# A change to a kernel

A Trainium2 kernel in Tile for eight cores. Each change is traced through the code before it is run; then its result is given, and at the end why.

## The inputs

From the reference program:

~~~python
kernel_name = 'mk_hybrid_d1_jaxref_r8_1b6fe1'
~~~

The reference program's inputs, by name, type and shape, before any split over the cores:

~~~text
L0_attn_a_hidden_states: bfloat16 [8, 256, 256]
L0_attn_a_q_a_w: bfloat16 [192, 256]
L0_attn_a_q_a_ln_w: bfloat16 [192]
L0_attn_a_q_a_ln_b: bfloat16 [192]
L0_attn_a_q_b_w: bfloat16 [2048, 192]
L0_attn_a_q_rope_w: bfloat16 [1024, 192]
L0_attn_a_kv_a_w: bfloat16 [128, 256]
L0_attn_a_kv_a_ln_w: bfloat16 [64]
L0_attn_a_kv_a_ln_b: bfloat16 [64]
L0_attn_a_kv_b_w: bfloat16 [4096, 64]
L0_attn_a_o_w: bfloat16 [256, 2048]
L0_attn_b_W_in: bfloat16 [1024, 256]
L0_attn_b_conv_w: bfloat16 [512, 512]
L0_attn_b_W_x: bfloat16 [160, 512]
L0_attn_b_W_dt: bfloat16 [512, 128]
L0_attn_b_b_dt: bfloat16 [512]
L0_attn_b_D: bfloat16 [512]
L0_attn_b_W_out: bfloat16 [256, 512]
L0_ffn_gate_cp: bfloat16 [2033]
L0_ffn_up_cp: bfloat16 [2033]
L0_ffn_down_cp: bfloat16 [2033]
~~~

## The kernel

This version passes the check below. Parts that the changes do not touch are left out, as marked.

~~~python
import math
import ml_dtypes
import numpy as np
import concourse.bass as bass
from concourse import mybir
from concourse.masks import make_identity
F32 = mybir.dt.float32
BF = mybir.dt.bfloat16
AF = mybir.ActivationFunctionType
ALU = mybir.AluOpType
NCORES = 8
NT = 8
NS = 5
N_CP = 2033
N_SAMPLES = 262144
EPS = 1e-5
SCALE = 1.0 / math.sqrt(192.0)
ALLAX = ("core_a", "core_b", "hbm")
def input_shard_spec():
    return {
        "L0_attn_a_hidden_states": (ALLAX, None, None),
        "L0_attn_a_q_b_w": (ALLAX, None),
        "L0_attn_a_q_rope_w": (ALLAX, None),
        "L0_attn_a_kv_b_w": (ALLAX, None),
        "L0_attn_a_o_w": (None, ALLAX),
        "L0_attn_b_W_in": (None, "hbm"),
        "L0_attn_b_conv_w": (("core_a", "core_b"), None),
        "L0_attn_b_D": (("core_a", "core_b"),),
        "L0_attn_b_W_out": (ALLAX, None),
    }
def _spline_table():
# ... lines 32 to 39 left out
    taps = np.stack([np.clip(i + k - 1, 0, N_CP - 1) - (254 * core + 2 * p - 3) for k in range(4)])
    low = np.clip(taps.min(0).reshape(NCORES, 128, 2, 128).min(-1), 0, NT - NS)
    beta = np.zeros((NCORES, 128, 2, NS, 128), np.float64)
    for k in range(4):
        tap = taps[k] - low[core, p, half]
        assert tap.min() >= 0 and tap.max() < NS
        np.add.at(beta, (core, p, half, tap, col), w[k])
    mask = (low[..., None] == np.arange(4)).astype(np.float64)
    bf = ml_dtypes.bfloat16
    return beta.reshape(NCORES * 128, 2 * NS * 128).astype(bf), mask.reshape(NCORES * 128, 8).astype(bf)
def _rope_tables():
    inv = 1.0 / 10000.0 ** (np.arange(0, 64, 2, dtype=np.float32) / 64)
    fr = np.outer(np.arange(256, dtype=np.float32), inv)
    emb = np.concatenate([fr, fr], -1)
    cos, sin = np.cos(emb), np.sin(emb)
    sgn = np.concatenate([-np.ones(32), np.ones(32)])
    ssin = sin * sgn
    cq = np.concatenate([cos.T, cos.T], 0)
    sq = np.concatenate([ssin.T, ssin.T], 0)
    ck = np.concatenate([cos[:128], cos[128:]], 1)
    sk = np.concatenate([ssin[:128], ssin[128:]], 1)
    bf = ml_dtypes.bfloat16
    return np.concatenate([cq, sq], 1).astype(bf), np.concatenate([ck, sk], 1).astype(bf)
class _Op:
    def __init__(self, eng, dur, fn, deps, bank, frees, prio):
        self.eng, self.dur, self.fn, self.deps, self.bank, self.frees, self.prio = eng, dur, fn, deps, bank, frees, prio
        self.end = self.val = self.held = None
class _Plan:
    def __init__(self, banks, fill):
        self.ops, self.free, self.banks, self.fill = [], {}, {k: 0.0 for k in banks}, fill
    def op(self, eng, dur, fn, *deps, bank=False, frees=None, prio=0, ahead=0.0):
        o = _Op(eng, dur, fn, deps, bank, frees, prio)
        o.ahead = ahead
        self.ops.append(o)
        return o
    def start(self, o):
        t = self.free.get(o.eng, 0.0)
        for d in o.deps:
            if isinstance(d, tuple):
                if d[0].end is None:
                    return None
                t = max(t, d[0].end + d[1])
            else:
                t = max(t, d)
        if o.bank:
            if not self.banks:
                return None
            t = max(t, min(self.banks.values()))
        return t
    def run(self):
        while self.ops:
            _, t, _, i = min((t - o.ahead, t, o.prio, i) for i, o in enumerate(self.ops) for t in (self.start(o),) if t is not None)
            o = self.ops.pop(i)
            gap = t - self.free.get("T", 0.0)
            if o.eng == "T" and self.fill and gap > 0.3:
                idle = [k for k, f in self.banks.items() if f <= self.free.get("T", 0.0)]
                if len(idle) > 1:
                    self.fill(idle[-1], int(gap * 3.4))
            if o.bank:
                o.held = min(self.banks, key=self.banks.get)
                del self.banks[o.held]
                o.val = o.fn(o.held)
            else:
                o.val = o.fn()
            o.end = t + o.dur
            self.free[o.eng] = o.end
            if o.frees is not None:
                self.banks[o.frees.held] = o.end + 0.15
def kernel(tc, ins, outs):
    nc = tc.nc
    I = {k.replace("L0_", ""): v for k, v in ins.items()}
    out = outs[0]
    V, S, G, T = nc.vector, nc.scalar, nc.gpsimd, nc.tensor
    ENG = mybir.EngineType
    beta_np, shift_np = _spline_table()
    beta_d = nc.inline_tensor(beta_np, name="beta_tab")
    shift_d = nc.inline_tensor(shift_np, name="shift_tab")
    rq_np, rk_np = _rope_tables()
    ropeq_d = nc.inline_tensor(rq_np, name="ropeq_tab")
    ropek_d = nc.inline_tensor(rk_np, name="ropek_tab")
    zero_d = nc.inline_tensor(np.zeros((4, 15), ml_dtypes.bfloat16), name="zero_tab")
    cpd = nc.dram_tensor("cp_pad", [3 * 2048 + 15], BF)
    with tc.sbuf_pool(name="wp", bufs=1) as W, tc.sbuf_pool(name="wk", bufs=2) as K, \
            tc.psum_pool(name="ps", bufs=1) as PS, tc.manual_schedule():
        def st(shape, dt, name):
            return W.tile(shape, dt, name=name)
        def bank(i, dt=F32):
            return PS.tile([128, 512] if dt == F32 else [128, 1024], dt, name="b%d" % i, tag="b%d" % i, bufs=1)
# ... lines 128 to 130 left out
        qa = st([96, 8, 256], BF, "qa")
        vs = st([128, 256], BF, "vs")
        va = st([128, 8, 256], BF, "va")
        fs = st([128, 768], BF, "fs")
        fa = st([128, 8, 768], BF, "fa")
        bs = st([128, 384], BF, "bs")
        ba = st([128, 8, 384], BF, "ba")
        os_ = st([128, 2, 256], BF, "os")
# ... lines 139 to 148 left out
        qlb = st([96, 2], BF, "qlb")
        klw = st([128, 1], BF, "klw")
        klb = st([128, 1], BF, "klb")
        cw = st([128, 3, NT], BF, "cw")
        shift = st([128, 2, 4], BF, "shift")
# ... lines 154 to 173 left out
        make_identity(nc, ident[:])
        for m, nm in enumerate(("ffn_gate_cp", "ffn_up_cp", "ffn_down_cp")):
            G.dma_start(out=cpd[15 + 2048 * m:15 + 2048 * m + N_CP].rearrange("(o n) -> o n", o=1), in_=I[nm].rearrange("(o n) -> o n", o=1))
        G.dma_start(out=bass.AP(cpd, 0, [[2048, 4], [1, 15]]), in_=zero_d[:, :])
# ... lines 178 to 204 left out
        def rstd_pow(mv):
            ve = K.tile([128, 1], F32, name="ve")
            V.tensor_scalar(ve[:], mv[:, 1:2], EPS, None, op0=ALU.add)
            rs = K.tile([128, 1], F32, name="rs")
            G.tensor_tensor(rs[:], ve[:], mhalf[:], op=ALU.pow)
            return rs
        def rstd_sqrt(mv, n):
            sd = K.tile([128, n], F32, name="sd%d" % n)
            S.activation(sd[:], mv[:, :, 1], AF.Sqrt, bias=epst[:])
            rs = K.tile([128, n], F32, name="rq%d" % n)
            V.reciprocal(rs[:], sd[:])
            return rs
        def stats(src, dst):
            s6 = K.tile([128, 6], F32, name="s6")
            V.bn_stats(s6[:], src)
            V.bn_aggr(dst, s6[:])
        with tc.collective(replica_groups=[list(range(NCORES))],
                           shared_outs=[qa[:], va[:], fa[:], ba[:], oa[0][:], oa[1][:], ra[:]], sems=7) as cc:
            def bcast(i, dst, src):
                inc = cc.remote_dma_broadcast_einops(dst, src, remote_sem=cc.sems[i], repeat="R p f -> S p R f")
                cc.wait_inc(cc.sems[i], inc, acquire=[dst])
            def busy(n):
                pz = bank(3)
                for _ in range(n):
                    T.matmul(pz[:], lhsT=ident[:], rhs=x[:].rearrange("p b h -> p (b h)"), start=True, stop=True)
            pr = bank(4, BF)
            for c in range(2):
                for k in range(2):
                    T.transpose(pr[0:96, c * 256 + k * 128:c * 256 + k * 128 + 128], qrw[:, c * 96:c * 96 + 96], perm[:, k * 128:k * 128 + 128])
            S.activation(rs_[:].rearrange("p c f -> p (c f)"), pr[0:96, 0:512], AF.Copy)
            bcast(6, ra[:], rs_[:].rearrange("p c f -> p (c f)"))
            mvx = st([128, 2, 2], F32, "mvx")
# ... lines 237 to 242 left out
            for c in range(2):
                for h in range(2):
                    T.matmul(pa[0:96, c * 128 + h * 64:c * 128 + h * 64 + 64], lhsT=qbw[:, h, c * 96:c * 96 + 96],
                             rhs=kvbw[:, 2 * h, :], start=True, stop=True)
            S.activation(qs[:].rearrange("p c f -> p (c f)"), pa[0:96, 0:256], AF.Copy)
            bcast(0, qa[:], qs[:].rearrange("p c f -> p (c f)"))
            G.dma_start(out=klw[0:64, :], in_=I["attn_a_kv_a_ln_w"].rearrange("(p o) -> p o", o=1))
            G.dma_start(out=klb[0:64, :], in_=I["attn_a_kv_a_ln_b"].rearrange("(p o) -> p o", o=1))
            G.dma_start(out=dvec[:], in_=I["attn_b_D"].rearrange("(p o) -> p o", o=1))
            G.dma_start(out=wo[:], in_=I["attn_b_W_out"][:, :])
# ... lines 253 to 258 left out
            for hb in range(2):
                for c in range(2):
                    T.transpose(pw[:, hb * 320 + c * 96:hb * 320 + c * 96 + 96], qaw[:, c, hb * 128:hb * 128 + 128], ident[0:96, 0:96])
                T.transpose(pw[:, hb * 320 + 192:hb * 320 + 320], kvaw[:, hb * 128:hb * 128 + 128], ident[:])
            S.activation(wat[:].rearrange("p a b -> p (a b)"), pw[:, 0:640], AF.Copy)
            xt = st([128, 2, 256], BF, "xt")
            for b in range(2):
# ... lines 266 to 288 left out
            sq = K.tile([128, 2], F32, name="sdq")
# ... lines 290 to 292 left out
            sk_ = K.tile([128, 2], F32, name="sdk")
            S.activation(sk_[:], mvk[:, :, 1], AF.Sqrt, bias=epst[:])
            rq = K.tile([128, 2], F32, name="rqq")
            V.reciprocal(rq[:], sq[:])
            nmq = K.tile([128, 1], F32, name="nmq")
# ... lines 298 to 304 left out
            rk = K.tile([128, 2], F32, name="rqk")
            V.reciprocal(rk[:], sk_[:])
            nmk = K.tile([128, 2], F32, name="nmk")
            V.scalar_tensor_tensor(out=nmk[:], in0=mvk[:, :, 0], scalar=-1.0, in1=rk[:], op0=ALU.mult, op1=ALU.mult)
            for b in range(2):
                S.activation(kc[:, b, 128:192], plk[:, b * 128:b * 128 + 64], AF.Identity, scale=rk[:, b:b + 1], bias=nmk[:, b:b + 1])
            owt = st([128, 2, 256], BF, "owt")
            qt = st([96, 2, 256], BF, "qt")
            V.tensor_scalar(qt[:, 0, :], pq[0][0:96, 0:256], qlf[:, 0:1], qlf[:, 2:3], op0=ALU.mult, op1=ALU.add)
            S.activation(qt[:, 1, :], pq[1][0:96, 0:256], AF.Identity, scale=qlf[:, 1:2], bias=qlf[:, 3:4])
            S.activation(kc[:, :, 0:64], kc[:, :, 128:192], AF.Copy)
            S.activation(warm[:], ones[:], AF.Exp)
            busy(2)
# ... lines 318 to 320 left out
            k1 = K.tile([128, 2, 64], BF, name="k1")
            k2 = K.tile([128, 2, 64], BF, name="k2")
            V.tensor_tensor(k1[:], pkv[:, :, 64:128], ck, op=ALU.mult)
            V.tensor_tensor(k2[:, :, 0:32], pkv[:, :, 96:128], sk[:, :, 0:32], op=ALU.mult)
            V.tensor_tensor(k2[:, :, 32:64], pkv[:, :, 64:96], sk[:, :, 32:64], op=ALU.mult)
            V.tensor_tensor(kc[:, :, 64:128], k1[:], k2[:], op=ALU.add)
            def key_affine():
                for e in range(2):
                    h = slice(64 * e, 64 * e + 64)
                    for i, v in enumerate((klw, klb)):
                        V.tensor_copy(kle[h, 2 * e + i:2 * e + i + 1], v[0:64, :])
            dg = st([128, 2, NS, 3, 128], BF, "dg")
            cws = st([128, 2, 4, NS * 3], BF, "cws")
            cwh = st([128, 2, 2, NS * 3], BF, "cwh")
            cwb = st([128, 2, NS * 3], BF, "cwb")
            def windows():
                for hb in range(2):
                    for k in range(4):
                        G.tensor_tensor(cws[:, hb, k, :].rearrange("p (j m) -> p j m", m=3), cw[:, :, k:k + NS].rearrange("p m j -> p j m"),
                                        shift[:, hb, k:k + 1].unsqueeze(2).to_broadcast([128, NS, 3]), op=ALU.mult)
                G.tensor_tensor(cwh[:], cws[:, :, 0:2, :], cws[:, :, 2:4, :], op=ALU.add)
                G.tensor_tensor(cwb[:], cwh[:, :, 0, :], cwh[:, :, 1, :], op=ALU.add)
            def diagonals(hb):
                G.affine_select(out=dg[:, hb, :, :, :].rearrange("p j m r -> p (j m) r"),
                                in_=cwb[:, hb, :].unsqueeze(2).to_broadcast([128, NS * 3, 128]),
                                compare_op=ALU.is_equal, fill=0.0, base=0, pattern=[[0, NS * 3], [-1, 128]], channel_multiplier=1)
            windows()
            diagonals(0)
            kt = st([128, 2, 256], BF, "kt")
            def keys(plan):
                def tr(k):
                    pk = bank(k, BF)
                    for e in range(2):
                        for b in range(2):
                            T.transpose(pk[:, e * 256 + b * 128:e * 256 + b * 128 + 128], kc[:, b, e * 64:e * 64 + 128], ident[:])
                    return pk
                a = plan.op("V", 0.28, key_affine, 0.7, prio=-0.5)
                t = plan.op("T", 0.27, tr, 0.9, bank=True, prio=0)
                e0 = plan.op("V", 0.32, lambda: V.tensor_scalar(kt[:, 0, :], t.val[:, 0:256], kle[:, 0:1], kle[:, 1:2], op0=ALU.mult, op1=ALU.add),
                             (t, 0.2), (a, 0.1), prio=0)
                e1 = plan.op("S", 0.45, lambda: S.activation(kt[:, 1, :], t.val[:, 256:512], AF.Identity, scale=kle[:, 2:3], bias=kle[:, 3:4]),
                             (t, 0.2), (a, 0.1), (e0, -1.0), frees=t, prio=0)
                plan.op("V", 0.14, lambda: [V.tensor_copy(v[64:128, :], v[0:64, :]) for v in (klw, klb)], (a, 2.5), prio=3)
                return e0, e1
            def prep_v(plan):
                def tr(k):
                    pr2 = bank(k, BF)
                    for h in range(2):
                        for c in range(2):
                            T.transpose(pr2[:, h * 256 + c * 128:h * 256 + c * 128 + 128], ow[:, c, h * 128:h * 128 + 128], ident[:])
                    return pr2
                def mm(k):
                    pv = bank(k)
                    for h in range(2):
                        T.matmul(pv[h * 64:h * 64 + 64, 0:256], lhsT=kvbw[:, 2 * h + 1, :], rhs=owt[:, h, :], start=True, stop=True)
                    return pv
                t = plan.op("T", 0.27, tr, 1.5, bank=True, prio=3)
                e = plan.op("S", 0.48, lambda: S.activation(owt[:].rearrange("p a b -> p (a b)"), t.val[:, 0:512], AF.Copy), (t, 0.2), frees=t, prio=3)
                m = plan.op("T", 0.27, mm, (e, 0.17), bank=True, prio=3)
                e = plan.op("S", 0.27, lambda: S.activation(vs[:], m.val[:, 0:256], AF.Copy), (m, 0.2), frees=m, prio=3)
                return plan.op("G", 0.4, lambda: bcast(1, va[:], vs[:]), (e, 0.1), prio=3)
            cvd = st([128, 512], BF, "cvd")
            def cvd_mul():
                V.tensor_scalar(cvd[:], cvw[:], dvec[:, 0:1], None, op0=ALU.mult)
            cvt = st([128, 4, 128], BF, "cvt")
            def prep_b(plan):
                def tr(k_):
                    pc = bank(k_, BF)
                    for k in range(4):
                        T.transpose(pc[:, k * 128:k * 128 + 128], cvd[:, k * 128:k * 128 + 128], ident[:])
                    T.transpose(pc[:, 512:640], wiz[:], ident[:])
                    for k in range(4):
                        T.transpose(pc[:, 640 + k * 32:640 + k * 32 + 32], wo[:, k * 128:k * 128 + 128], ident[0:32, 0:32])
                    return pc
                def mm(k_):
                    pm = bank(k_)
                    for k in range(4):
                        T.matmul(pm[:, 0:128], lhsT=wix[:, k, :], rhs=cvt[:, k, :], start=(k == 0), stop=(k == 3))
                    return pm
                v = plan.op("V", 0.27, cvd_mul, 8.0, prio=20)
                t = plan.op("T", 0.67, tr, (v, 0.12), 13.0, bank=True, prio=20)
                c = plan.op("S", 0.48, lambda: S.activation(cvt[:].rearrange("p a b -> p (a b)"), t.val[:, 0:512], AF.Copy), (t, 0.2), prio=20)
                e = plan.op("S", 0.27, lambda: S.activation(bs[:, 128:384], t.val[:, 512:768], AF.Copy), (c, 0.0), frees=t, prio=20)
                m = plan.op("T", 0.27, mm, (c, 0.17), bank=True, prio=20)
                e = plan.op("S", 0.16, lambda: S.activation(bs[:, 0:128], m.val[:, 0:128], AF.Copy), (m, 0.2), (e, 0.0), frees=m, prio=20)
                plan.op("G", 0.4, lambda: bcast(3, ba[:], bs[:]), (e, 0.1), prio=20)
            def prep_f(plan):
                pf = [None, None]
                def mm(hb, js):
                    if js[0] == 0:
                        pf[hb] = bank((7, 1)[hb])
                    for j in js:
                        T.matmul(pf[hb][:, 0:384], lhsT=beta[:, hb, j, :], rhs=dg[:, hb, j, :, :].rearrange("p m r -> p (m r)"),
                                 start=(j == 0), stop=(j == NS - 1))
                def evac(hb):
                    S.activation(fs[:, hb * 384:hb * 384 + 256], pf[hb][:, 0:256], AF.Copy)
                    S.activation(fs[:, hb * 384 + 256:hb * 384 + 384].rearrange("p (q d) -> p q d", q=4),
                                 pf[hb][:, 256:384].rearrange("p (d q) -> p q d", q=4), AF.Copy)
                g = plan.op("G", 1.85, lambda: diagonals(1), prio=6)
                ends = []
                for hb in range(2):
                    m = plan.op("T", 0.4, lambda hb=hb: mm(hb, (0, 1)), (g, 0.1) if hb else 4.0, prio=10)
                    m = plan.op("T", 0.6, lambda hb=hb: mm(hb, (2, 3, 4)), (m, 0.0), prio=10)
                    ends.append(plan.op("S", 0.43, lambda hb=hb: evac(hb), (m, 0.2), prio=10))
                plan.op("G", 0.4, lambda: bcast(2, fa[:], fs[:]), *[(e, 0.1) for e in ends], prio=10)
                return ends
            qav = qa[:].rearrange("p r (c f) -> p r c f", c=2)
            rav = ra[:].rearrange("p r (c f) -> p r c f", c=2)
            qe = st([128, 8, 256], BF, "qe")
            qo = st([128, 8, 256], BF, "qo")
            ctxT = st([128, 8, 256], BF, "ctxT")
            rcs = st([128, 32], F32, "rcs")
            cosb = ropeq[:, 0:256].unsqueeze(1).to_broadcast([128, 2, 256])
            sinb = ropeq[:, 256:512].unsqueeze(1).to_broadcast([128, 2, 256])
            v2 = lambda t: t.rearrange("p (u s) -> p u s", u=2)
            def queries(plan, d):
                g2 = slice(2 * d, 2 * d + 2)
                pr = 2 * d - 1.5
                at = (0.0, 0.0, 2.0, 4.0)[d]
                def mm(b, k):
                    p_ = bank(b)
                    for u in range(2):
                        for c in range(2):
                            T.matmul(p_[:, u * 256:u * 256 + 256],
                                     lhsT=(qav[:, 2 * d + u, c, :], rav[:, 2 * d + u, c, 0:128], rav[:, 2 * d + u, c, 128:256])[k], rhs=qt[:, c, :],
                                     start=(c == 0), stop=(c == 1))
                    return p_
                def mult(k, src):
                    t_ = K.tile([128, 2, 256], BF, name="t%d" % k, bufs=4)
                    V.tensor_tensor(t_[:], v2(src[:]), (cosb, sinb)[k - 1], op=ALU.mult)
                    return t_
                def copy():
                    raw = K.tile([128, 512], BF, name="raw")
                    V.tensor_copy(raw[:], m1.val[:])
                    return raw
                def swap():
                    rot = K.tile([128, 512], BF, name="rot")
                    for k in range(4):
                        nc.sync.dma_start(out=rot[k * 32:k * 32 + 32, :], in_=c1.val[(k ^ 1) * 32:(k ^ 1) * 32 + 32, :])
                    return rot
                def add(e):
                    h = slice(64 * e, 64 * e + 64)
                    eng.tensor_tensor((qo, qe)[e][h, g2, :], t1.val[h], t2.val[h], op=ALU.add)
                m1 = plan.op("T", 0.5, lambda b: mm(b, 1), at, bank=True, prio=pr)
                if d < 2:
                    t1 = plan.op("V", 0.6, lambda: mult(1, m1.val), (m1, 0.18), frees=m1, prio=pr)
                    m2 = plan.op("T", 0.5, lambda b: mm(b, 2), (m1, 0.0), bank=True, prio=pr)
                    t2 = plan.op("V", 0.6, lambda: mult(2, m2.val), (m2, 0.18), frees=m2, prio=pr)
                else:
                    c1 = plan.op("V", 0.6, copy, (m1, 0.18), frees=m1, prio=pr)
                    s1 = plan.op("SP", 2.2, swap, (c1, 0.1), prio=pr)
                    t1 = plan.op("V", 0.34, lambda: mult(1, c1.val), (c1, 0.13), prio=pr)
                    t2 = plan.op("V", 0.34, lambda: mult(2, s1.val), (s1, 2.0), prio=pr)
                m0 = plan.op("T", 0.5, lambda b: mm(b, 0), at, (m1, 0.0), bank=True, prio=pr)
                a0 = plan.op("S", 0.48, lambda: S.activation(qe[0:64, g2, :], v2(m0.val[0:64, :]), AF.Copy), (m0, 0.2), prio=pr)
                a1 = plan.op("S", 0.48, lambda: S.activation(qo[64:128, g2, :], v2(m0.val[64:128, :]), AF.Copy), (a0, 0.0), frees=m0, prio=pr)
                eng, name, dur = (V, "V", 0.34) if d == 0 else (G, "G", 1.1)
                e1 = plan.op(name, dur, lambda: add(1), (t1, 0.1), (t2, 0.1), prio=pr)
                e0 = plan.op(name, dur, lambda: add(0), (e1, 0.0), prio=pr)
                return [[(a0, 0.17), (e1, 0.15)], [(a1, 0.17), (e0, 0.15)]]
            def pair(plan, p, qs_, ks):
                def scores(b, e):
                    ps_ = bank(b)
                    for kb in range(2):
                        T.matmul(ps_[:, kb * 256:kb * 256 + 256], lhsT=kt[:, e, kb * 128:kb * 128 + 128], rhs=(qe, qo)[e][:, p, :], start=True, stop=True)
                    return ps_
                def exp(s_):
                    pt_ = K.tile([128, 2, 256], BF, name="pt", bufs=16)
                    S.activation(pt_[:].rearrange("p a b -> p (a b)"), s_.val[:], AF.Exp, scale=SCALE)
                    return pt_
                def values(b):
                    pc_ = bank(b)
                    for e in range(2):
                        for qb in range(2):
                            o0 = (qb * 2 + e) * 65
                            for kb in range(2):
                                T.matmul(pc_[:, o0:o0 + 65], lhsT=es[e].val[:, kb, qb * 128:qb * 128 + 128], rhs=kc[:, kb, 128:193], start=(kb == 0), stop=(kb == 1))
                    return pc_[:, 0:260].rearrange("p (g f) -> p g f", f=65)
                rc = rcs[:, 4 * p:4 * p + 4].unsqueeze(2)
                def scale():
                    cx = K.tile([128, 4, 64], BF, name="cx", bufs=8)
                    V.tensor_tensor(cx[:], v.val[:, :, 0:64], rc.to_broadcast([128, 4, 64]), op=ALU.mult)
                    return cx
                def tr(b):
                    px_ = bank(b, BF)
                    cxf = c.val[:].rearrange("p g f -> p (g f)")
                    for qb in range(2):
                        T.transpose(px_[:, qb * 128:qb * 128 + 128], cxf[:, qb * 128:qb * 128 + 128], ident[:])
                    return px_
                es = []
                for e in range(2):
                    s_ = plan.op("T", 0.265, lambda b, e=e: scores(b, e), *qs_[e], (ks[e], 0.17), bank=True, prio=p)
                    es.append(plan.op("S", 0.48, lambda s_=s_: exp(s_), (s_, 0.2), frees=s_, prio=p))
                v = plan.op("T", 0.28, values, (es[0], 0.17), (es[1], 0.17), bank=True, prio=p)
                r = plan.op("V", 0.09, lambda: V.reciprocal(rc, v.val[:, :, 64:65]), (v, 0.2), prio=p, ahead=0.1)
                c = plan.op("V", 0.34, scale, (r, 0.127), frees=v, prio=p, ahead=0.1)
                t = plan.op("T", 0.14, tr, (c, 0.12), bank=True, prio=p)
                x_ = plan.op("V", 0.32, lambda: V.tensor_scalar(ctxT[:, p, :], t.val[:, 0:256], klw[:, 0:1], klb[:, 0:1], op0=ALU.mult, op1=ALU.add),
                             (t, 0.2), frees=t, prio=p)
                return r, es[1], x_
            def ctx_t(p, cx):
                px_ = bank(6, BF)
                cxf = cx[:].rearrange("p g f -> p (g f)")
                for qb in range(2):
                    T.transpose(px_[:, qb * 128:qb * 128 + 128], cxf[:, qb * 128:qb * 128 + 128], ident[:])
                dst = ctxT[:, p, :] if isinstance(p, int) else ctxT[:, p, :].rearrange("p o q -> p (o q)")
                V.tensor_scalar(dst, px_[:, 0:256], klw[:, 0:1], klb[:, 0:1], op0=ALU.mult, op1=ALU.add)
            res = []
            def res_start():
                res[:] = res or [bank(7), bank(1)]
                for b in range(2):
                    T.matmul(res[b][:, 0:256], lhsT=ident[:], rhs=x[:, b, :], start=True, stop=True)
            def o_mm(p):
                for b in range(2):
                    T.matmul(res[b][:, 0:256], lhsT=ctxT[:, p, b * 128:b * 128 + 128], rhs=va[:, p, :], start=False, stop=True, skip_group_check=True)
            def attention():
                plan = _Plan((3, 5, 6, 0, 2, 4), None)
                plan.free.update(V=0.7, S=1.8, G=4.0)
                ks = keys(plan)
                qs_ = [queries(plan, d) for d in range(4)]
                pairs = [pair(plan, p, qs_[p // 2], ks) for p in range(8)]
                v = prep_v(plan)
                banks = prep_f(plan)
                prep_b(plan)
                plan.op("S", 1.4, lambda: S.activation(warm[:], ones[:], AF.Silu), *[(pr[1], 0.0) for pr in pairs], prio=9)
                b = plan.op("V", 0.45, bounds, *[(pr[0], 0.13) for pr in pairs], prio=9)
                t = plan.op("T", 0.05, total, (b, 0.12), bank=True, prio=9)
                plan.op("V", 0.3, lambda: flagged(t.val), (t, 0.2), frees=t, prio=9)
                o = plan.op("T", 0.28, res_start, *[(e, 0.17) for e in banks], prio=15)
                for p in range(8):
                    o = plan.op("T", 0.27, lambda p=p: o_mm(p), (o, 0.0), (pairs[p][2], 0.12), (v, 4.5), prio=15)
                plan.run()
            def attention_max():
                res_start()
                with tc.For_i(0, 8) as p:
                    pcx = bank(5)
                    for e in range(2):
                        for qb in range(2):
                            ps_ = bank(3)
                            T.matmul(ps_[:, 0:256], lhsT=(qe, qo)[e][:, bass.ds(p, 1), qb * 128:qb * 128 + 128].rearrange("p o q -> p (o q)"), rhs=kt[:, e, :], start=True, stop=True)
                            mx = K.tile([128, 1], F32, name="mx")
                            V.reduce_max(mx[:], ps_[:, 0:256], axis=mybir.AxisListType.X)
                            nm = K.tile([128, 1], F32, name="nm")
                            V.tensor_scalar(nm[:], mx[:], -SCALE, None, op0=ALU.mult)
                            pe = K.tile([128, 256], BF, name="pe")
                            S.activation(pe[:], ps_[:, 0:256], AF.Exp, scale=SCALE, bias=nm[:])
# ... lines 567 to 569 left out
                            pet = K.tile([128, 256], BF, name="pet")
# ... lines 571 to 575 left out
                    rc = K.tile([128, 4], F32, name="rcm")
                    V.reciprocal(rc[:].unsqueeze(2), pcv[:, :, 64:65])
                    cx = K.tile([128, 4, 64], BF, name="cx", bufs=8)
# ... lines 579 to 587 left out
            xns = [st([128, 256], BF, "xns%d" % b) for b in range(2)]
            def fill(k, n):
                pz = bank(k)
                for _ in range(n):
                    T.matmul(pz[:], lhsT=ident[:], rhs=x[:].rearrange("p b h -> p (b h)"), start=True, stop=True)
            def moments(b):
                s6 = K.tile([128, 6], F32, name="s6b", bufs=4)
                mv = K.tile([128, 1, 2], F32, name="mvb", bufs=4)
                ve = K.tile([128, 1], F32, name="veb", bufs=4)
                rs = K.tile([128, 1], F32, name="rsb", bufs=4)
                return mv, rs, (lambda: V.bn_stats(s6[:], res[b][:, 0:256]),
                                lambda: V.bn_aggr(mv[:, 0, :], s6[:]),
                                lambda: V.tensor_scalar(ve[:], mv[:, 0, 1:2], EPS, None, op0=ALU.add),
                                lambda: G.tensor_tensor(rs[:], ve[:], mhalf[:], op=ALU.pow))
            def scaled(plan, b, mv, rs, ready, prio):
                return plan.op("V", 0.46, lambda: V.tensor_scalar(xns[b][:], res[b][:, 0:256], mv[:, 0, 0:1], rs[:, 0:1], op0=ALU.subtract, op1=ALU.mult),
                               ready, prio=prio, ahead=0.25)
            def norm(plan, b, ready, prio, begun=None):
                mv, rs, fs_ = begun or moments(b)
                p = (plan.op("V", 0.33, fs_[0], ready, prio=prio), 0.127) if begun is None else ready
                p = plan.op("V", 0.08, fs_[1], p, prio=prio, ahead=0.25)
                p = plan.op("V", 0.07, fs_[2], (p, 0.127), prio=prio, ahead=0.25)
                p = plan.op("G", 0.51, fs_[3], (p, 0.155), prio=prio, ahead=0.25)
                return scaled(plan, b, mv, rs, (p, 0.07), prio)
            def turn(plan, b, ready, prio):
                def tr(k):
                    pt = bank(k, BF)
                    for hb in range(2):
                        T.transpose(pt[:, hb * 128:hb * 128 + 128], xns[b][:, hb * 128:hb * 128 + 128], ident[:])
                    return pt
                t = plan.op("T", 0.14, tr, ready, bank=True, prio=prio)
                return plan.op("S", 0.27, lambda: S.activation(hts[b][:], t.val[:, 0:256].rearrange("p (a s) -> p a s", a=2), AF.Copy), (t, 0.19),
                               frees=t, prio=prio)
            def gated(plan, b, nblk, gate_l, up_l, down_r, ready, prio):
                ht, it_ = hts[b], its[b]
                def proj(k, wl, j):
                    p_ = bank(k)
                    for u in range(2):
                        for hb in range(2):
                            T.matmul(p_[:, u * 128:u * 128 + 128], lhsT=wl(j + u, hb), rhs=ht[:, hb, :], start=(hb == 0), stop=(hb == 1))
                    return p_
                def silu(g):
                    sg = K.tile([128, 256], BF, name="sg", bufs=8)
                    S.activation(sg[:], g.val[:, 0:256], AF.Silu)
                    return sg
                def mult(j, g, p, u, n):
                    V.tensor_tensor(it_[:, j:j + 2, :].rearrange("p a b -> p (a b)")[:, u:u + n], p.val[:, u:u + n], g.val[:, u:u + n], op=ALU.mult)
                def down(js):
                    for j in js:
                        T.matmul(res[b][:, 0:256], lhsT=it_[:, j, :], rhs=down_r(j), start=False, stop=(j == nblk - 1), skip_group_check=True)
                def gate(j):
                    g = plan.op("T", 0.27, lambda k: proj(k, gate_l, j), (ready, 0.17), bank=True, prio=prio)
                    return plan.op("S", 0.27, lambda: silu(g), (g, 0.2), frees=g, prio=prio)
                gs = {0: gate(0)}
                for j in range(0, nblk, 2):
                    last = j + 2 == nblk
                    if not last:
                        gs[j + 2] = gate(j + 2)
                    p = plan.op("T", 0.27, lambda k, j=j: proj(k, up_l, j), (ready, 0.17), bank=True, prio=prio)
                    n = 128 if last else 256
                    for u in range(0, 256, n):
                        m = plan.op("V", 0.07 + n / 960, lambda j=j, g=gs[j], p=p, u=u, n=n: mult(j, g, p, u, n), (p, 0.17), (gs[j], 0.15),
                                    frees=p if u + n == 256 else None, prio=prio)
                        js = [j + u // 128] if last else [j, j + 1]
                        d = plan.op("T", 0.135 * len(js), lambda js=js: down(js), (m, 0.12), *([(d, 0.0)] if j + u else []), prio=prio - 0.5)
                return d
            def ffn(plan, b, ready, prio):
                return gated(plan, b, 8,
                             lambda j, hb: fav[:, j, hb, 0:128],
                             lambda j, hb: fav[:, j, hb, 128:256],
                             lambda j: fav[:, :, j % 2, 256 + (j // 2) * 32:256 + (j // 2) * 32 + 32], ready, prio)
            def mixer(plan, b, ready, prio):
                return gated(plan, b, 4,
                             lambda j, hb: bav[:, 2 * j + hb, 1, :],
                             lambda j, hb: bav[:, 2 * j + hb, 0, :],
                             lambda j: bav[:, :, 2, j * 32:j * 32 + 32], ready, prio)
            def final(plan, b, ready, prio):
                n = norm(plan, b, ready, prio)
                d = ffn(plan, b, turn(plan, b, (n, 0.12), prio), prio)
                def send():
                    V.tensor_copy(os_[:, b, :], res[b][:, 0:256])
                    bcast(4 + b, oa[b][:], os_[:, b, :])
                    nc.sync.dma_start(out=out[:, b * 128:b * 128 + 128, :].rearrange("r p h -> p r h"), in_=oa[b][:])
                plan.op("V", 0.33, send, (d, 0.17), prio=prio)
# ... lines 672 to 674 left out
            def bounds():
                V.tensor_reduce(m[:, 0:1], rcs[:], axis=mybir.AxisListType.X, op=ALU.max)
                V.tensor_reduce(m[:, 1:2], rcs[:], axis=mybir.AxisListType.X, op=ALU.min)
                V.tensor_scalar(m[:, 2:3], m[:, 0:1], 1e30, None, op0=ALU.is_gt)
                V.tensor_scalar(m[:, 3:4], m[:, 1:2], 1e-30, None, op0=ALU.is_lt)
            def total(k):
                pb = bank(k)
                T.matmul(pb[0:1, 0:2], lhsT=ones[:], rhs=m[:, 2:4], start=True, stop=True)
                return pb
            def flagged(pb):
                V.tensor_reduce(fsum[:], pb[0:1, 0:2], axis=mybir.AxisListType.X, op=ALU.add)
                V.tensor_copy(flag[:], fsum[:])
            attention()
# ... lines 688 to 693 left out
            with tc.If(redo > 0):
# ... lines 695 to 697 left out
                S.activation(warm[:], ones[:], AF.Silu)
            plan = _Plan((0, 3, 5, 6, 4, 2), fill)
            plan.free["T"] = 0.3
            for b in range(2):
                if b == 0:
                    n = scaled(plan, b, *first[b][:2], 1.6, b)
                else:
                    n = norm(plan, b, 1.25, b, first[b])
                f = ffn(plan, b, turn(plan, b, (n, 0.12), b), b)
# ... lines 707 to 711 left out
~~~

## The check

Each version is built for the chip and then run in the instruction-level simulator with its race detector on. The run must end, and the outputs must be finite and agree with the reference within bounds. A version can fail by a data race, a semaphore race, a deadlock, NaN or inf, wrong values, a read of memory that it has not written, or a refusal by the build. The simulator fills memory that was never written with NaN and refuses most reads of bytes that still belong to an earlier tile. Tile gives a tile its slot at its first write; tiles of one tag take their slots in the order in which the code first writes them, while other ready work may be reordered; a deadlock over slots is found when the kernel is built.

## Change 1, to the kernel above

~~~diff
--- before.py
+++ after.py
@@ -65,15 +65,16 @@
         self.eng, self.dur, self.fn, self.deps, self.bank, self.frees, self.prio = eng, dur, fn, deps, bank, frees, prio
         self.end = self.val = self.held = None
 class _Plan:
-    def __init__(self, banks, fill):
-        self.ops, self.free, self.banks, self.fill = [], {}, {k: 0.0 for k in banks}, fill
+    def __init__(self, banks, fill, weight=0.0):
+        self.ops, self.free, self.banks, self.fill, self.weight = [], {}, {k: 0.0 for k in banks}, fill, weight
     def op(self, eng, dur, fn, *deps, bank=False, frees=None, prio=0, ahead=0.0):
-        o = _Op(eng, dur, fn, deps, bank, frees, prio)
+        one = isinstance(eng, str)
+        o = _Op((eng,) if one else eng, (dur,) if one else dur, (fn,) if one else fn, deps, bank, frees, prio)
         o.ahead = ahead
         self.ops.append(o)
         return o
     def start(self, o):
-        t = self.free.get(o.eng, 0.0)
+        t = 0.0
         for d in o.deps:
             if isinstance(d, tuple):
                 if d[0].end is None:
@@ -85,24 +86,26 @@
             if not self.banks:
                 return None
             t = max(t, min(self.banks.values()))
-        return t
+        k = min(range(len(o.eng)), key=lambda i: max(t, self.free.get(o.eng[i], 0.0)) + o.dur[i])
+        return max(t, self.free.get(o.eng[k], 0.0)), k
     def run(self):
         while self.ops:
-            _, t, _, i = min((t - o.ahead, t, o.prio, i) for i, o in enumerate(self.ops) for t in (self.start(o),) if t is not None)
+            _, _, i, t, k = min((s[0] - o.ahead + self.weight * o.prio, o.prio, i, *s) for i, o in enumerate(self.ops) for s in (self.start(o),) if s)
             o = self.ops.pop(i)
+            eng, fn = o.eng[k], o.fn[k]
             gap = t - self.free.get("T", 0.0)
-            if o.eng == "T" and self.fill and gap > 0.3:
+            if eng == "T" and self.fill and gap > 0.3:
                 idle = [k for k, f in self.banks.items() if f <= self.free.get("T", 0.0)]
                 if len(idle) > 1:
                     self.fill(idle[-1], int(gap * 3.4))
             if o.bank:
                 o.held = min(self.banks, key=self.banks.get)
                 del self.banks[o.held]
-                o.val = o.fn(o.held)
+                o.val = fn(o.held)
             else:
-                o.val = o.fn()
-            o.end = t + o.dur
-            self.free[o.eng] = o.end
+                o.val = fn()
+            o.end = t + o.dur[k]
+            self.free[eng] = o.end
             if o.frees is not None:
                 self.banks[o.frees.held] = o.end + 0.15
 def kernel(tc, ins, outs):
@@ -347,6 +350,9 @@
             windows()
             diagonals(0)
             kt = st([128, 2, 256], BF, "kt")
+            def evac(plan, dst, src, n, *deps, **kw):
+                return plan.op(("S", "V"), (0.05 + n / 1200, 0.07 + n / 960), (lambda: S.activation(dst, src(), AF.Copy), lambda: V.tensor_copy(dst, src())),
+                               *deps, **kw)
             def keys(plan):
                 def tr(k):
                     pk = bank(k, BF)
@@ -375,9 +381,9 @@
                         T.matmul(pv[h * 64:h * 64 + 64, 0:256], lhsT=kvbw[:, 2 * h + 1, :], rhs=owt[:, h, :], start=True, stop=True)
                     return pv
                 t = plan.op("T", 0.27, tr, 1.5, bank=True, prio=3)
-                e = plan.op("S", 0.48, lambda: S.activation(owt[:].rearrange("p a b -> p (a b)"), t.val[:, 0:512], AF.Copy), (t, 0.2), frees=t, prio=3)
+                e = evac(plan, owt[:].rearrange("p a b -> p (a b)"), lambda: t.val[:, 0:512], 512, (t, 0.2), frees=t, prio=3)
                 m = plan.op("T", 0.27, mm, (e, 0.17), bank=True, prio=3)
-                e = plan.op("S", 0.27, lambda: S.activation(vs[:], m.val[:, 0:256], AF.Copy), (m, 0.2), frees=m, prio=3)
+                e = evac(plan, vs[:], lambda: m.val[:, 0:256], 256, (m, 0.2), frees=m, prio=3)
                 return plan.op("G", 0.4, lambda: bcast(1, va[:], vs[:]), (e, 0.1), prio=3)
             cvd = st([128, 512], BF, "cvd")
             def cvd_mul():
@@ -399,10 +405,10 @@
                     return pm
                 v = plan.op("V", 0.27, cvd_mul, 8.0, prio=20)
                 t = plan.op("T", 0.67, tr, (v, 0.12), 13.0, bank=True, prio=20)
-                c = plan.op("S", 0.48, lambda: S.activation(cvt[:].rearrange("p a b -> p (a b)"), t.val[:, 0:512], AF.Copy), (t, 0.2), prio=20)
-                e = plan.op("S", 0.27, lambda: S.activation(bs[:, 128:384], t.val[:, 512:768], AF.Copy), (c, 0.0), frees=t, prio=20)
+                c = evac(plan, cvt[:].rearrange("p a b -> p (a b)"), lambda: t.val[:, 0:512], 512, (t, 0.2), prio=20)
+                e = evac(plan, bs[:, 128:384], lambda: t.val[:, 512:768], 256, (c, 0.0), frees=t, prio=20)
                 m = plan.op("T", 0.27, mm, (c, 0.17), bank=True, prio=20)
-                e = plan.op("S", 0.16, lambda: S.activation(bs[:, 0:128], m.val[:, 0:128], AF.Copy), (m, 0.2), (e, 0.0), frees=m, prio=20)
+                e = evac(plan, bs[:, 0:128], lambda: m.val[:, 0:128], 128, (m, 0.2), (e, 0.0), frees=m, prio=20)
                 plan.op("G", 0.4, lambda: bcast(3, ba[:], bs[:]), (e, 0.1), prio=20)
             def prep_f(plan):
                 pf = [None, None]
@@ -412,16 +418,14 @@
                     for j in js:
                         T.matmul(pf[hb][:, 0:384], lhsT=beta[:, hb, j, :], rhs=dg[:, hb, j, :, :].rearrange("p m r -> p (m r)"),
                                  start=(j == 0), stop=(j == NS - 1))
-                def evac(hb):
-                    S.activation(fs[:, hb * 384:hb * 384 + 256], pf[hb][:, 0:256], AF.Copy)
-                    S.activation(fs[:, hb * 384 + 256:hb * 384 + 384].rearrange("p (q d) -> p q d", q=4),
-                                 pf[hb][:, 256:384].rearrange("p (d q) -> p q d", q=4), AF.Copy)
                 g = plan.op("G", 1.85, lambda: diagonals(1), prio=6)
                 ends = []
                 for hb in range(2):
                     m = plan.op("T", 0.4, lambda hb=hb: mm(hb, (0, 1)), (g, 0.1) if hb else 4.0, prio=10)
                     m = plan.op("T", 0.6, lambda hb=hb: mm(hb, (2, 3, 4)), (m, 0.0), prio=10)
-                    ends.append(plan.op("S", 0.43, lambda hb=hb: evac(hb), (m, 0.2), prio=10))
+                    e = evac(plan, fs[:, hb * 384:hb * 384 + 256], lambda hb=hb: pf[hb][:, 0:256], 256, (m, 0.2), prio=10)
+                    ends += [e, evac(plan, fs[:, hb * 384 + 256:hb * 384 + 384].rearrange("p (q d) -> p q d", q=4),
+                                     lambda hb=hb: pf[hb][:, 256:384].rearrange("p (d q) -> p q d", q=4), 128, (e, 0.0), prio=10)]
                 plan.op("G", 0.4, lambda: bcast(2, fa[:], fs[:]), *[(e, 0.1) for e in ends], prio=10)
                 return ends
             qav = qa[:].rearrange("p r (c f) -> p r c f", c=2)
@@ -458,7 +462,7 @@
                     for k in range(4):
                         nc.sync.dma_start(out=rot[k * 32:k * 32 + 32, :], in_=c1.val[(k ^ 1) * 32:(k ^ 1) * 32 + 32, :])
                     return rot
-                def add(e):
+                def add(e, eng):
                     h = slice(64 * e, 64 * e + 64)
                     eng.tensor_tensor((qo, qe)[e][h, g2, :], t1.val[h], t2.val[h], op=ALU.add)
                 m1 = plan.op("T", 0.5, lambda b: mm(b, 1), at, bank=True, prio=pr)
@@ -472,11 +476,11 @@
                     t1 = plan.op("V", 0.34, lambda: mult(1, c1.val), (c1, 0.13), prio=pr)
                     t2 = plan.op("V", 0.34, lambda: mult(2, s1.val), (s1, 2.0), prio=pr)
                 m0 = plan.op("T", 0.5, lambda b: mm(b, 0), at, (m1, 0.0), bank=True, prio=pr)
-                a0 = plan.op("S", 0.48, lambda: S.activation(qe[0:64, g2, :], v2(m0.val[0:64, :]), AF.Copy), (m0, 0.2), prio=pr)
-                a1 = plan.op("S", 0.48, lambda: S.activation(qo[64:128, g2, :], v2(m0.val[64:128, :]), AF.Copy), (a0, 0.0), frees=m0, prio=pr)
-                eng, name, dur = (V, "V", 0.34) if d == 0 else (G, "G", 1.1)
-                e1 = plan.op(name, dur, lambda: add(1), (t1, 0.1), (t2, 0.1), prio=pr)
-                e0 = plan.op(name, dur, lambda: add(0), (e1, 0.0), prio=pr)
+                a0 = evac(plan, qe[0:64, g2, :], lambda: v2(m0.val[0:64, :]), 512, (m0, 0.2), prio=pr)
+                a1 = evac(plan, qo[64:128, g2, :], lambda: v2(m0.val[64:128, :]), 512, (a0, 0.0), frees=m0, prio=pr)
+                adds = lambda e: (lambda: add(e, V), lambda: add(e, G))
+                e1 = plan.op(("V", "G"), (0.34, 1.1), adds(1), (t1, 0.1), (t2, 0.1), prio=pr)
+                e0 = plan.op(("V", "G"), (0.34, 1.1), adds(0), (e1, 0.0), prio=pr)
                 return [[(a0, 0.17), (e1, 0.15)], [(a1, 0.17), (e0, 0.15)]]
             def pair(plan, p, qs_, ks):
                 def scores(b, e):
@@ -534,7 +538,7 @@
                 for b in range(2):
                     T.matmul(res[b][:, 0:256], lhsT=ctxT[:, p, b * 128:b * 128 + 128], rhs=va[:, p, :], start=False, stop=True, skip_group_check=True)
             def attention():
-                plan = _Plan((3, 5, 6, 0, 2, 4), None)
+                plan = _Plan((3, 5, 6, 0, 2, 4), None, 0.05)
                 plan.free.update(V=0.7, S=1.8, G=4.0)
                 ks = keys(plan)
                 qs_ = [queries(plan, d) for d in range(4)]
~~~

### Trace

1. The diff, hunk by hunk.
- `_Plan.__init__`, `op`: adds `weight`; engine, duration and function become tuples.
- `start`: returns `(t, k)`, where k is the engine that ends first.
- `run`: key becomes `t - ahead + weight*prio`, then prio, then index; the tie on t is dropped.
- New `evac`: a PSUM copy on S or V, 0.05+n/1200 against 0.07+n/960.
- `prep_v` (`owt`, `vs`), `prep_b` (`cvt`, `bs`) and `prep_f` (`fs`, banks 7 and 1) use `evac`; `prep_f` gives four ends, not two.
- `queries`: the copies into `qe`/`qo` use `evac`; the adds choose V or G.
- `attention`: weight 0.05. The last plan keeps 0.0.

2. Does the tuple unpacking hold? The key tuple is `(key, prio, i, t, k)` and the unpack is `_, _, i, t, k`. The `k` in the `idle` comprehension has its own scope. `if s` drops only None. Single ops are wrapped to one-element tuples. This part is sound.

3. Are the new operands legal? `V.tensor_copy` reads one PSUM tensor and writes SBUF bf16, which the Trainium skill's PSUM page allows for VectorE. `add(e, G)` reads `t1.val`, `t2.val` and writes `qe`/`qo`, all SBUF, so GpSimd meets no PSUM. The shapes match: [64,2,256] to [64,2,256], and [128,4,32] to [128,4,32].

4. Can a bank be released too early, or can the plan run out of banks? In `prep_b`, `e` frees t and depends on `(c, 0.0)`; a1 frees m0 and depends on `(a0, 0.0)`. Program order is thus reader before freer even on two engines. Every op with `frees=` needs no bank itself, nor any later bank op, so a free bank always returns. `res_start` waits on all four ends before it takes banks 7 and 1.

5. Pool slots: `pt` 16 slots for 16 exps, `cx` 8 for 8, `t1`/`t2` 4 for 4, `raw`/`rot` 2 for 2. Any order fits. In the last plan at most 4+4 `sg` tiles are live out of 8. The dropped tie on t harms nothing there.

6. The order of issue is now different, so which reads lean on order without a dep? `keys` holds `plan.op("V", 0.14, lambda: [V.tensor_copy(v[64:128, :], v[0:64, :]) ...], (a, 2.5), prio=3)`; call it cp. It fills `klw[64:128]` and `klb[64:128]`; the printed DMAs write only `klw[0:64, :]` and `klb[0:64, :]`. The reader is x_ in `pair`: `V.tensor_scalar(ctxT[:, p, :], t.val[:, 0:256], klw[:, 0:1], klb[:, 0:1], ...)` on all 128 partitions. Its deps are `(t, 0.2)` alone. Nothing orders it after cp but the plan's choice. Question: does cp still precede pair 0's x_?

7. Plan by hand, start V=0.7, S=1.8, G=4.0, T=0; six banks. Subscripts are d.
- T: m1_0 0–0.5, m2_0 –1.0, m0_0 –1.5, the key transpose –1.77, m1_1 –2.27, m2_1 –2.77, m0_1 –3.27.
- V: t1_0 0.7–1.3, t2_0 –1.9, `key_affine` 1.9–2.18 (key 1.875). So cp is ready at 2.18+2.5 = 4.68, with key t+0.15.
- S: a0_0 1.8–2.277, a1_0 –2.754 (V would end at 2.88), e1 of `keys` –3.204.
- V: e1_0 2.18–2.52, e0_0 –2.86, `keys` e0 –3.18, t1_1 –3.78, t2_1 –4.38.
- T: pair 0 scores 3.35–3.615 and –3.88, pair 1 scores –4.145 and –4.41. S: a0_1 3.47–3.947, exp00 –4.424.

8. The middle, where the change bites.
- G: `diagonals(1)`, key 4.0+0.3, runs 4.0–5.85, so G is shut to the adds.
- S: exp01 (key 4.424) beats a1_1 (4.449) and runs to 4.901. Now a1_1 ends at 5.378 on S but 4.983 on V, so it takes V, 4.38–4.983.
- At V=4.983: e1_1 ends at 5.323 on V against 6.95 on G, key 5.008; cp's key is 5.133. V runs e1_1 to 5.323.
- At 5.323: e0_1 key 5.348, cp 5.473. V runs e0_1 to 5.663.
- T: m1_2 4.53–5.03, values of pair 0 5.071–5.351, m0_2 –5.851. S: exp10 –5.378, exp11 –5.855.

9. The end of the race.
- At 5.663: r of pair 0 has key 5.563; cp has 5.813. V runs r to 5.753.
- At 5.753: c of pair 0 starts at 5.88 and, by `ahead=0.1`, has key 5.78; cp has 5.903. V runs c 5.88–6.22.
- T: s20 5.851–6.116, values of pair 1 –6.396, transpose of pair 0 (ready 6.34) 6.396–6.536.
- At 6.22: the raw copy of d=2 has key 6.22+0.125 = 6.345; cp has 6.37. V runs the copy to 6.82.
- At 6.82: r of pair 1 key 6.77, x_ of pair 0 (ready 6.736) key 6.82, cp 6.97. V runs r to 6.91.
- At 6.91: x_ key 6.91, c of pair 1 key 6.987, cp 7.06. x_ of pair 0 is emitted, and cp is still waiting.

10. Does Tile repair that? Its semaphores follow the order of emission: the late copy becomes a write after a read, so x_ reads `klw[64:128]` and `klb[64:128]` before any printed write. Previously a1 stayed on S and the d=1 adds on G, leaving V gaps for cp. Lines 128–130, 139–148, 154–173, 178–204 and others are left out; no printed line shows another write of those partitions.

11. Remaining places: `bounds` has its dep on every r; `o_mm` has x_ and the broadcast; `Silu` waits for every exp; `kle` is written by a, which both key ops name. None opens another hole.

12. Forecast: the added V load plus prio weighting should push the copy of `klw`/`klb` into partitions 64–127 behind the first x_, which then reads bytes never written. The order is fixed when the plan runs, so it is the same on every run. NaN in `ctxT` would follow from the same read. The hand plan has close keys (6.345 against 6.37), which leaves some doubt.

Verdict before the run: it reads memory that it has not written, or goes out of bounds (chance of passing: 14 in 100).

### Result

The version read memory that it had not written, or went out of bounds.

~~~text
concourse.bass_interp.WorkerFailure: Worker process crashed during simulation: 1 (exit code 1), 2 (exit code 1), 3 (exit code 1), 4 (exit code 1), 5 (exit code 1), 6 (exit code 1), 7 (exit code 1), 8 (exit code 1)
Worker 1 raised RuntimeError: Attempt to read data for sbuf tensor klw_128 (id: 29) accessed memory that's partially uninitialized
(The other workers' errors are in this exception's `raised`, and on stderr.)
~~~

## Trying a fix

Steps 6 and 9 found this fault: worker 1's partly uninitialized `klw_128` (id 29) is `klw`, whose partitions 64–127 x_ reads before cp. The repair supplies the missing dependency itself; a changed `prio` on cp would leave the order to estimated times.

~~~diff
--- before.py
+++ after.py
@@ -367,6 +367,6 @@
                 e1 = plan.op("S", 0.45, lambda: S.activation(kt[:, 1, :], t.val[:, 256:512], AF.Identity, scale=kle[:, 2:3], bias=kle[:, 3:4]),
                              (t, 0.2), (a, 0.1), (e0, -1.0), frees=t, prio=0)
-                plan.op("V", 0.14, lambda: [V.tensor_copy(v[64:128, :], v[0:64, :]) for v in (klw, klb)], (a, 2.5), prio=3)
-                return e0, e1
+                cp = plan.op("V", 0.14, lambda: [V.tensor_copy(v[64:128, :], v[0:64, :]) for v in (klw, klb)], (a, 2.5), prio=3)
+                return e0, e1, cp
             def prep_v(plan):
                 def tr(k):
@@ -521,5 +521,5 @@
                 t = plan.op("T", 0.14, tr, (c, 0.12), bank=True, prio=p)
                 x_ = plan.op("V", 0.32, lambda: V.tensor_scalar(ctxT[:, p, :], t.val[:, 0:256], klw[:, 0:1], klb[:, 0:1], op0=ALU.mult, op1=ALU.add),
-                             (t, 0.2), frees=t, prio=p)
+                             (t, 0.2), (ks[2], 0.1), frees=t, prio=p)
                 return r, es[1], x_
             def ctx_t(p, cx):
~~~

Every x_ now stays out of the plan until cp has been emitted, so both halves of `klw` and `klb` are written first. `ks` is otherwise indexed only with 0 and 1. The copy needs no bank and depends only on `key_affine`, so an x_ that holds a bank while it waits cannot block it. The remaining doubt is a second fault in the new order of issue, which the early crash may have hidden. Chance of passing: 88 in 100.

The patched version passed the check.

The pass confirms that the dependency closes the unwritten read and that no second fault followed, though the patched version was not run on a chip. It cures the fault: every x_ reads what cp writes, so `(ks[2], 0.1)` adds no order beyond the need. It gives up only the freedom to plan an x_ ahead of cp, while a waiting x_ keeps its bank; tuple engines, `evac` and weight stay.

## Why change 1 failed

The rule comes from the code: `run` calls each `fn` in the order the plan picks, so a dependence without a named dep rests on estimated times, and Tile can order only what was emitted. The passing kernel carried the same gap; its own plan, with no weight and fixed engines, happened to place the copy first. By the code a chip would be harmed too: rows 64–127 of `ctxT` would be scaled by stale bytes (not run).

The trace in hindsight. Steps 6 to 9 decided it: the unnamed dep, then the hand plan. Step 8's "exp01 (key 4.424)" and "runs to 4.901" are false: an exp op lasts 0.48, so exp00 ends at 4.427 and exp01 at 4.907, exp10 at 5.387, exp11 at 5.867. The same slip begins in step 7's "exp00 –4.424" and makes these times 0.003 to 0.006 too early: step 8's a1_1 key 4.449 (4.452) and its end of 5.378 on S (5.383), values of pair 0 (5.077–5.357) and m0_2 (–5.857), and step 9's s20 (5.857–6.122), values of pair 1 (–6.402) and ready time 6.736 (6.742). Step 9's transpose of pair 0 becomes 6.402–6.542; the picks on V stay the same. Step 7's "(V would end at 2.88)" is false at the pick of a1_0: e1_0 has been emitted by then and V is taken to 2.52, so V would end at 3.123; S is chosen either way. Step 11's "`Silu` waits for every exp" is false: its deps name `pr[1]`, eight of sixteen. Step 10's "leaving V gaps for cp" was a guess, not traced. The result agrees with the close pick of 6.345 over 6.37, though it does not show that pick itself, and it shows that the left-out lines do not fill those partitions of `klw` before the read. The read was refused before step 12's NaN could spread.

To carry over. When a change alters the key or engine choice of a planner that also fixes emission order, list each op's real reads and check that every writer is emitted before the plan runs or is reached through the named deps, directly or through other ops, and is not merely earlier by estimated time.
